# A change to a kernel

A Trainium2 kernel in Tile for eight cores. Each change is traced through the code before it is run; then its result is given, and at the end why.

## The inputs

From the reference program:

~~~python
kernel_name = 'mk_seq_postln_d1_jaxref_r8_7f47a7'
~~~

The reference program's inputs, by name, type and shape, before any split over the cores:

~~~text
L0_attn_x_BSE: bfloat16 [4, 1024, 128]
L0_attn_w_q: bfloat16 [128, 16, 64]
L0_attn_w_k: bfloat16 [128, 16, 64]
L0_attn_w_v: bfloat16 [128, 16, 64]
L0_attn_w_o: bfloat16 [128, 16, 64]
L0_ffn_W_exp: bfloat16 [128, 512]
L0_ffn_b_exp: bfloat16 [512]
L0_ffn_up_weights: bfloat16 [9, 256, 2, 2]
L0_ffn_up_bias: bfloat16 [512]
L0_ffn_down_weights: bfloat16 [9, 256, 2, 2]
L0_ffn_W_con: bfloat16 [512, 128]
L0_ffn_b_con: bfloat16 [128]
L0_ffn_down_bias: bfloat16 [128]
~~~

## The kernel

This version passes the check below.

~~~python
from contextlib import ExitStack
import concourse.bass as bass
from concourse import mybir
from concourse.libnrt import PhysicalAddress, get_dma_mask_from_physical, logical_to_physical_core_id
from concourse.masks import make_identity
BF = mybir.dt.bfloat16
F32 = mybir.dt.float32
I32 = mybir.dt.int32
ALU = mybir.AluOpType
ACT = mybir.ActivationFunctionType
AX = mybir.AxisListType
PSUM = bass.MemoryType.PSUM
EPS = 1e-5
EROOT = (0.03564453125, (128 * EPS) ** 0.5 - 0.03564453125)
RG = [list(range(8))]
def input_shard_spec():
    return {
        "L0_attn_x_BSE": (("core_a", "core_b"), None, None),
        "L0_attn_w_q": (None, "hbm", None),
        "L0_attn_w_k": (None, "hbm", None),
        "L0_attn_w_v": (None, "hbm", None),
        "L0_attn_w_o": (None, "hbm", None),
    }
def kernel(tc, ins, outs):
    nc = tc.nc
    out = outs[0]
    x = ins["L0_attn_x_BSE"]
    with ExitStack() as es:
        cst = es.enter_context(tc.tile_pool(name="cst", bufs=1))
        wrk = es.enter_context(tc.tile_pool(name="wrk", bufs=4))
        ptp = es.enter_context(tc.tile_pool(name="ptp", bufs=6))
        sps = es.enter_context(tc.tile_pool(name="sps", bufs=2, space=PSUM))
        ops = es.enter_context(tc.tile_pool(name="ops", bufs=2, space=PSUM))
        mps = es.enter_context(tc.tile_pool(name="mps", bufs=2, space=PSUM))
        def misc(name="misc", dt=F32):
            nmisc[0] += 1
            early = nmisc[0] <= 10 and nmisc[0] % 2 == 0
            return (ops if early else mps).tile([128, 512] if dt == F32 else [128, 1024], dt, name=name, tag="o" if early else "misc")
        nmisc = [0]
        ident = cst.tile([128, 128], BF, name="ident")
        make_identity(nc, ident[:])
        xk = cst.tile([128, 8, 128], BF, name="xk")
        wq = cst.tile([128, 512], BF, name="wq")
        wk = cst.tile([128, 512], BF, name="wk")
        wv = cst.tile([128, 512], BF, name="wv")
        wo = cst.tile([128, 512], BF, name="wo")
        def load_heads(eng, dst, key):
            eng.dma_start(out=dst[:], in_=ins[key][:, :, :].rearrange("e h k -> e (h k)"))
        nc.sync.dma_start(out=xk[:, 0:2, :], in_=x[0, 0:256, :].rearrange("(j p) d -> p j d", p=128))
        load_heads(nc.scalar, wk, "L0_attn_w_k")
        load_heads(nc.sync, wq, "L0_attn_w_q")
        load_heads(nc.scalar, wv, "L0_attn_w_v")
        nc.sync.dma_start(out=xk[:, 2:8, :], in_=x[0, 256:1024, :].rearrange("(j p) d -> p j d", p=128))
        load_heads(nc.sync, wo, "L0_attn_w_o")
        rank = nc.sync.partition_id()
        pid = nc.partition_id()
        par = pid % 2
        chunk = pid // 2
        other = chunk * 2 + (1 - par)
        nc.scalar.preload_act_table(ACT.Exp)
        wz = cst.tile([128, 128], BF, name="wz")
        nc.vector.memset(wz[:], 0.0)
        va = cst.tile([128, 8, 8, 65], BF, name="va")
        nc.gpsimd.memset(va[:, :, :, 64:65], 1.0)
        bw = [ins["L0_ffn_up_weights"], ins["L0_ffn_down_weights"]]
        wst = [cst.tile([128, 2, 2 ** s * 4], BF, name=f"wst{s}") for s in range(7)]
        for s in range(7):
            r = 2 ** s
            n = 64 // r
            for side in range(2):
                src = bw[side][s, bass.ds(chunk * 64, 64), :, :].rearrange("(n w) a b -> n (w a b)", w=r)
                nc.sync.dma_start(out=wst[s][:, side, :], in_=src.unsqueeze(1).to_broadcast([n, 2 * r, 4 * r]))
        w7 = cst.tile([128, 2, 2, 4], BF, name="w7")
        w8 = cst.tile([128, 2, 2, 4], BF, name="w8")
        for side in range(2):
            nc.sync.dma_start(out=w7[:, side, :, :], in_=bw[side][7, :, :, :].rearrange("(n p) a b -> p n (a b)", p=128))
            nc.sync.dma_start(out=w8[:, side, :, :], in_=bw[side][8, :, :, :].rearrange("(n p) a b -> p n (a b)", p=128))
        wexp = cst.tile([128, 128], BF, name="wexp")
        nc.sync.dma_start(out=wexp[:], in_=ins["L0_ffn_W_exp"][:, bass.ds(chunk * 128, 128)])
        wcon = cst.tile([128, 4, 128], BF, name="wcon")
        nc.sync.dma_start(out=wcon[:], in_=ins["L0_ffn_W_con"][:, :].rearrange("(c p) d -> p c d", p=128))
        bexp = cst.tile([128, 1], BF, name="bexp")
        upb = cst.tile([128, 4], BF, name="upb")
        brow = cst.tile([128, 129], BF, name="brow")
        nc.gpsimd.memset(brow[:], 0.0)
        nc.gpsimd.memset(brow[0:1, 128:129], EROOT[0])
        nc.gpsimd.memset(brow[32:33, 128:129], EROOT[1])
        with nc.allow_non_contiguous_dma(reason="small bias columns"):
            nc.sync.dma_start(out=bexp[:], in_=ins["L0_ffn_b_exp"][bass.ds(chunk * 128, 128)].rearrange("(p o) -> p o", o=1))
            nc.sync.dma_start(out=upb[:], in_=ins["L0_ffn_up_bias"][:].rearrange("(c p) -> p c", p=128))
        nc.sync.dma_start(out=brow[0:1, 0:128], in_=ins["L0_ffn_b_con"][:].rearrange("(o d) -> o d", o=1))
        nc.sync.dma_start(out=brow[1:2, 0:128], in_=ins["L0_ffn_down_bias"][:].rearrange("(o d) -> o d", o=1))
        cent = cst.tile([128, 128], BF, name="cent")
        nc.gpsimd.tensor_scalar(out=cent[:], in0=ident[:], scalar1=1.0, scalar2=-1.0 / 128, op0=ALU.mult, op1=ALU.add)
        hcent = cst.tile([128, 128], BF, name="hcent")
        nc.gpsimd.tensor_scalar(out=hcent[:], in0=ident[:], scalar1=0.5, scalar2=-1.0 / 256, op0=ALU.mult, op1=ALU.add)
        nhalf = cst.tile([128, 4], F32, name="nhalf")
        nc.gpsimd.memset(nhalf[:], -0.5)
        ones2 = cst.tile([128, 128], BF, name="ones2")
        nc.gpsimd.memset(ones2[:], 1.0)
        xT = cst.tile([128, 1024], BF, name="xT")
        qT = cst.tile([128, 4, 1024], BF, name="qT")
        kT = cst.tile([128, 4, 1024], BF, name="kT")
        def evac(eng, dst, src):
            if eng == "a":
                nc.scalar.copy(dst, src)
            else:
                nc.vector.tensor_copy(dst, src)
        def proj_x(t, eng):
            ps = misc("xtp", BF)
            for b in range(2):
                nc.tensor.transpose(ps[:, b * 128:(b + 1) * 128], xk[:, 2 * t + b, :], ident[:])
            evac(eng, xT[:, 256 * t:256 * t + 256], ps[:, 0:256])
        def proj_qk(t, w, dst, hp0, n, eng):
            ps = misc("qkp")
            for i in range(n):
                hp = hp0 + i
                nc.tensor.matmul(ps[:, i * 256:(i + 1) * 256], lhsT=w[:, hp * 128:(hp + 1) * 128], rhs=xT[:, 256 * t:256 * t + 256], start=True, stop=True)
            evac(eng, dst[:, hp0:hp0 + n, 256 * t:256 * t + 256], ps[:, 0:n * 256].rearrange("p (n q) -> p n q", n=n))
        def proj_v(j, eng):
            ps = misc("vp")
            nc.tensor.matmul(ps[:], lhsT=xT[:, j * 128:(j + 1) * 128], rhs=wv[:], start=True, stop=True)
            evac(eng, va[:, j, :, 0:64], ps[:].rearrange("p (h k) -> p h k", h=8))
        woT = cst.tile([128, 4, 128], BF, name="woT")
        def proj_wo():
            ps = misc("wop")
            for c in range(4):
                nc.tensor.matmul(ps[:, c * 128:(c + 1) * 128], lhsT=wo[:, c * 128:(c + 1) * 128], rhs=cent[:], start=True, stop=True)
            nc.vector.tensor_copy(woT[:].rearrange("p a b -> p (a b)"), ps[:])
        def projections(t):
            e = "v"
            return [
                lambda: proj_x(t, e),
                lambda: proj_qk(t, wq, qT, 0, 2, e),
                lambda: proj_qk(t, wk, kT, 0, 2, e),
                lambda: proj_v(2 * t, e),
                lambda: proj_v(2 * t + 1, e),
                lambda: proj_qk(t, wq, qT, 2, 2, e),
                lambda: proj_qk(t, wk, kT, 2, 2, e),
            ]
        class Unit:
            pass
        units = []
        for t in range(4):
            for hp in range(4):
                order = list(range(t))
                order.insert(0 if t == 1 and hp == 3 else min(t, 1), None)
                for k, jp in enumerate(order):
                    u = Unit()
                    u.t, u.hp, u.jp = t, hp, jp
                    u.diag = jp is None
                    u.first = k == 0
                    u.last = k == t
                    units.append(u)
        def s_mm(u):
            t, hp = u.t, u.hp
            ps = sps.tile([128, 2, 512], F32, name="s", tag="s")
            p = ptp.tile([128, 2, 512], BF, name="pt", tag="pt")
            def mm(dst, hh, j, q0, n):
                r0 = hh * 64
                nc.tensor.matmul(dst, lhsT=kT[r0:r0 + 64, hp, j * 128:(j + 1) * 128], rhs=qT[r0:r0 + 64, hp, q0:q0 + n], start=True, stop=True, skip_group_check=True)
            if u.diag:
                for hh in range(2):
                    mm(ps[:, hh, 0:256], hh, 2 * t, 256 * t, 256)
                for hh in range(2):
                    mm(ps[:, hh, 256:384], hh, 2 * t + 1, 256 * t + 128, 128)
                nc.scalar.activation(p[:, :, 0:384], ps[:, :, 0:384], ACT.Exp, scale=0.125)
                pm = p[:].rearrange("p h (b q) -> p h b q", q=128)[:, :, 0::2, :]
                nc.gpsimd.affine_select(out=pm, in_=pm, pattern=[[0, 2], [0, 2], [1, 128]], compare_op=ALU.is_ge, fill=0.0, base=0, channel_multiplier=-1)
            else:
                for b in range(2):
                    for hh in range(2):
                        mm(ps[:, hh, b * 256:(b + 1) * 256], hh, 2 * u.jp + b, 256 * t, 256)
                nc.scalar.activation(p[:], ps[:], ACT.Exp, scale=0.125)
            u.p = p
        rall = cst.tile([128, 4, 4, 2, 2], F32, name="rall")
        ot = [cst.tile([128, 4, 256], BF, name=f"ot{t}") for t in range(2)]
        obox = {}
        def av_mm(u):
            t, hp = u.t, u.hp
            if u.first:
                obox[(t, hp)] = ops.tile([128, 512], F32, name="o", tag="o")
            o = obox[(t, hp)][:, 0:260].rearrange("p (a b c) -> p a b c", a=2, b=2)
            blocks = []
            for hh in range(2):
                if u.diag:
                    blocks += [(0, hh, 2 * t, 0), (1, hh, 2 * t, 128), (1, hh, 2 * t + 1, 256)]
                else:
                    blocks += [(qt, hh, 2 * u.jp + b, b * 256 + qt * 128) for b in range(2) for qt in range(2)]
            for i, (qt, hh, j, c0) in enumerate(blocks):
                nc.tensor.matmul(o[:, qt, hh, :], lhsT=u.p[:, hh, c0:c0 + 128], rhs=va[:, j, 2 * hp + hh, :], start=(u.first and i == 0), stop=u.last, skip_group_check=True)
            if u.last:
                r = rall[:, t, hp, :, :]
                nc.vector.reciprocal(r, o[:, :, :, 64])
                on = wrk.tile([128, 2, 2, 64], BF, name="on", tag="on")
                nc.vector.tensor_tensor(out=on[:], in0=o[:, :, :, 0:64], in1=r.unsqueeze(3).to_broadcast([128, 2, 2, 64]), op=ALU.mult)
                u.on = on
        def o_transpose(*us):
            ps = misc("otp", BF)
            for i, u in enumerate(us):
                for qt in range(2):
                    nc.tensor.transpose(ps[:, i * 256 + qt * 128:i * 256 + (qt + 1) * 128], u.on[:, qt, :, :].rearrange("p h k -> p (h k)"), ident[:])
            t, hp, n = us[0].t, us[0].hp, len(us)
            nc.vector.tensor_copy(ot[t % 2][:, hp:hp + n, :].rearrange("p a b -> p (a b)"), ps[:, 0:n * 256])
        ysend = [cst.tile([128, 128], BF, name=f"ysend{t}") for t in range(4)]
        yrecv = [cst.tile([128, 8, 128], BF, name=f"yrecv{t}") for t in range(3)]
        ylast = cst.tile([128, 128], BF, name="ylast")
        fown = cst.tile([128, 2], BF, name="fown")
        nc.gpsimd.memset(fown[:], 0.0)
        flast = cst.tile([128, 8, 2], BF, name="flast")
        yown = [cst.tile([128, 128], F32, name=f"yown{t}") for t in range(4)]
        pre = [cst.tile([128, 129], F32, name=f"pre{t}") for t in range(4)]
        for t in range(4):
            nc.gpsimd.memset(pre[t][:, 128:129], (128 * EPS) ** 0.5)
        x1T = cst.tile([128, 512], BF, name="x1T")
        fsend = cst.tile([128, 512], BF, name="fsend")
        frecv = cst.tile([128, 8, 512], BF, name="frecv")
        fevery = cst.tile([128, 8, 512], BF, name="fevery")
        fcount = cst.tile([1, 1], I32, name="fcount")
        fm = cst.tile([128, 1], BF, name="fm")
        onec = cst.tile([128, 1], BF, name="onec")
        nc.gpsimd.memset(onec[:], 1.0)
        wsend = cst.tile([128, 260], BF, name="wsend")
        nc.gpsimd.memset(wsend[:], 0.0)
        wall = cst.tile([128, 8, 260], BF, name="wall")
        every = [cst.tile([128, 8, 128], BF, name=f"every{t}") for t in range(4)]
        for t in range(4):
            nc.vector.memset(every[t][:], 0.0)
        class Norm:
            def __init__(self, srcs):
                n = self.n = len(srcs)
                self.srcs = srcs
                self.st = wrk.tile([128, n, 6], F32, name="st", tag=f"st{n}")
                self.mv = wrk.tile([128, n, 2], F32, name="mv", tag=f"mv{n}")
                self.ve = wrk.tile([128, n], F32, name="ve", tag=f"ve{n}")
                self.rs = wrk.tile([128, n], F32, name="rs", tag=f"rs{n}")
            def stats(self, i):
                nc.vector.bn_stats(out=self.st[:, i, :], in_=self.srcs[i])
            def aggr(self, i):
                nc.vector.bn_aggr(out=self.mv[:, i, :], in_=self.st[:, i, :])
            def rstd(self):
                nc.vector.tensor_scalar_add(self.ve[:], self.mv[:, :, 1], EPS)
                nc.gpsimd.tensor_tensor(self.rs[:], self.ve[:], nhalf[:, 0:self.n], op=ALU.pow)
            def apply(self, i, dst):
                nc.vector.tensor_scalar(out=dst, in0=self.srcs[i], scalar1=self.mv[:, i, 0:1], scalar2=self.rs[:, i:i + 1], op0=ALU.subtract, op1=ALU.mult)
        class CNorm:
            def __init__(self, srcs):
                n = self.n = len(srcs)
                self.srcs = srcs
                self.sq = wrk.tile([128, n], F32, name="sq", tag=f"sq{n}")
                self.rs = wrk.tile([128, n], F32, name="rs", tag=f"rs{n}")
            def square(self, i, on_act):
                if on_act:
                    junk = wrk.tile([128, 129], BF, name="junk", tag="junka")
                    nc.scalar.activation(junk[:], self.srcs[i], ACT.Square, accum_out=self.sq[:, i:i + 1])
                else:
                    junk = wrk.tile([128, 129], BF, name="junk", tag="junkv")
                    nc.vector.scalar_tensor_tensor(out=junk[:], in0=self.srcs[i], scalar=1.0, in1=self.srcs[i], op0=ALU.mult, op1=ALU.mult, accum_out=self.sq[:, i:i + 1])
            def rstd(self):
                nc.gpsimd.tensor_tensor(self.rs[:], self.sq[:], nhalf[:, 0:self.n], op=ALU.pow)
            def apply(self, i, dst):
                nc.vector.tensor_scalar(out=dst, in0=self.srcs[i][:, 0:128], scalar1=self.rs[:, i:i + 1], scalar2=128 ** 0.5, op0=ALU.mult, op1=ALU.mult)
        def ln_stats(srcs):
            a = Norm(srcs)
            for i in range(a.n):
                a.stats(i)
            for i in range(a.n):
                a.aggr(i)
            a.rstd()
            return a
        def ln_apply(a, dsts):
            for i, d in enumerate(dsts):
                a.apply(i, d)
        with tc.collective(replica_groups=RG, shared_outs=[wall[:]] + [b[:] for b in yrecv[:3]] + [e[:] for e in every] + [frecv[:], fevery[:], ylast[:], flast[:]], sems=12) as cc:
            def bcast(dst, src, k):
                inc = cc.remote_dma_broadcast_einops(dst[:], src[:], remote_sem=cc.sems[k], repeat="R p f -> S p R f")
                cc.wait_inc(cc.sems[k], inc, acquire=[dst[:]])
            def route(arm, rank):
                phys = logical_to_physical_core_id(arm.logical - arm.logical % 8 + rank, arm.node_id_4)
                pa = PhysicalAddress.from_phys(phys, node_id=arm.node_id_4)
                return dict(pid=pa.pnc, routing_id=pa.rid, dma_engine_mask=get_dma_mask_from_physical(int(arm) % 128, phys))
            def arrivals(arm, ranks):
                me = int(arm) % 128
                base = arm.logical - arm.logical % 8
                return sum(get_dma_mask_from_physical(logical_to_physical_core_id(base + r, arm.node_id_4), me).bit_count() for r in ranks)
            def y_mm(y, t, hp):
                for qt in range(2):
                    yq = y[:, qt * 128:(qt + 1) * 128]
                    if hp is None:
                        lh = xT[:, 256 * t:256 * t + 256].rearrange("p (q two) -> p two q", two=2)[:, qt, :]
                        nc.tensor.matmul(yq, lhsT=lh, rhs=hcent[:], start=(qt == 0), stop=False, skip_group_check=True)
                    else:
                        lh = ot[t % 2][:, hp, :].rearrange("p (q two) -> p two q", two=2)[:, qt, :]
                        nc.tensor.matmul(yq, lhsT=lh, rhs=woT[:, hp, :], start=False, stop=(hp == 3), skip_group_check=True)
            def finish_t(t):
                y = misc("y")
                y_mm(y, t, None)
                for hp in range(4):
                    y_mm(y, t, hp)
                send_t(t, y)
                nc.vector.tensor_copy(yown[t][:], y[:, bass.ds(par * 128, 128)])
            def flags():
                rf = rall[:].rearrange("p t a b c -> p (t a b c)")
                g1 = wrk.tile([128, 64], F32, name="g1", tag="g1")
                g2 = wrk.tile([128, 64], F32, name="g2", tag="g2")
                nc.vector.tensor_scalar(out=g1[:], in0=rf, scalar1=1e-30, scalar2=None, op0=ALU.is_ge)
                nc.vector.scalar_tensor_tensor(out=g2[:], in0=rf, scalar=1e30, in1=g1[:], op0=ALU.is_le, op1=ALU.mult)
                nc.vector.tensor_reduce(out=fown[:, 0:1], in_=g2[:], axis=AX.X, op=ALU.min)
            def send_t(t, y):
                nc.vector.tensor_copy(ysend[t][:], y[:, bass.ds((1 - par) * 128, 128)])
                bcast(yrecv[t], ysend[t], t)
            def swap_last(y):
                nc.vector.tensor_copy(ysend[3][:], y[:, bass.ds((1 - par) * 128, 128)])
                nc.vector.tensor_copy(yown[3][:], y[:, bass.ds(par * 128, 128)])
                for arm in tc.SwitchCoreId([mybir.EngineType.Pool]):
                    peer = arm.logical % 8 ^ 1
                    cc.remote_dma(ylast[:], ysend[3][:], remote_sem=cc.sems[3], **route(arm, peer))
                    cc.wait_inc(cc.sems[3], arrivals(arm, [peer]), acquire=[ylast[:]])
                flags()
                bcast(flast, fown, 11)
            def recv_last():
                nc.vector.tensor_tensor(out=pre[3][:, 0:128], in0=yown[3][:], in1=ylast[:], op=ALU.add)
            def recv_t(t):
                nc.vector.tensor_tensor(out=pre[t][:, 0:128], in0=yown[t][:], in1=yrecv[t][:, bass.ds(other, 1), :].rearrange("p o d -> p (o d)"), op=ALU.add)
            def store(t, eng):
                ov = out[:, :, :].rearrange("b (t p two) d -> t p b (two d)", t=4, two=2)
                eng.dma_start(out=ov[t], in_=every[t][:].rearrange("p (b two) d -> p b (two d)", two=2))
            n1 = {}
            def norm1_stats():
                a = n1[0] = CNorm([pre[t][:] for t in range(3)])
                for t in range(3):
                    a.square(t, False)
                a.rstd()
            def count_flags():
                ps = misc("cnt")
                nc.tensor.matmul(ps[0:1, 0:1], lhsT=fm[:], rhs=onec[:], start=True, stop=True)
                nc.vector.tensor_copy(fcount[:], ps[0:1, 0:1])
            def exact_attention():
                qrow = cst.tile([128, 1], F32, name="qrow")
                krow = cst.tile([128, 1024], F32, name="krow")
                pen = cst.tile([128, 2, 1024], F32, name="pen")
                sf = cst.tile([128, 1024], F32, name="sf")
                pf = cst.tile([128, 1024], BF, name="pf")
                ptf = cst.tile([128, 8, 128], BF, name="ptf")
                qs = cst.tile([128, 256], BF, name="qs")
                ks = cst.tile([128, 1024], BF, name="ks")
                vs = cst.tile([128, 8, 2, 64], BF, name="vs")
                ws = cst.tile([128, 128], BF, name="ws")
                xs = cst.tile([128, 256], BF, name="xs")
                onf = cst.tile([128, 2, 64], BF, name="onf")
                otf = cst.tile([128, 128], BF, name="otf")
                yall = cst.tile([128, 4, 2, 128], F32, name="yall")
                sc = cst.tile([128, 4], F32, name="sc")
                ya = cst.tile([128, 4, 128], F32, name="ya")
                gf = cst.tile([128, 4, 512], BF, name="gf")
                gs = cst.tile([128, 5, 128], BF, name="gs")
                ofa = cst.tile([128, 512], BF, name="ofa")
                nc.gpsimd.iota(krow[:], pattern=[[1, 1024]], base=0, channel_multiplier=0, allow_small_or_imprecise_dtypes=True)
                nc.gpsimd.iota(qrow[:], pattern=[[0, 1]], base=0, channel_multiplier=2, allow_small_or_imprecise_dtypes=True)
                def rows(ap, qt):
                    return ap.rearrange("p (q two) -> p two q", two=2)[:, qt, :]
                for ti in range(4):
                    nc.vector.tensor_copy(xs[:], xT[:, bass.ds(ti * 256, 256)])
                    for qt in range(2):
                        y = misc("yf")
                        nc.tensor.matmul(y[:, 0:128], lhsT=rows(xs[:], qt), rhs=hcent[:], start=True, stop=True)
                        nc.vector.tensor_copy(yall[:, bass.ds(ti, 1), qt, :].rearrange("p o d -> p (o d)"), y[:, 0:128])
                        nc.vector.tensor_scalar(out=pen[:, qt, :], in0=krow[:], scalar1=qrow[:], scalar2=-3e38, op0=ALU.is_gt, op1=ALU.mult)
                        nc.vector.tensor_scalar(out=qrow[:], in0=qrow[:], scalar1=float(1 if qt == 0 else 255), scalar2=None, op0=ALU.add)
                    for hi in range(4):
                        nc.vector.tensor_copy(qs[:], qT[:, bass.ds(hi, 1), bass.ds(ti * 256, 256)].rearrange("p o q -> p (o q)"))
                        nc.vector.tensor_copy(ks[:], kT[:, bass.ds(hi, 1), :].rearrange("p o q -> p (o q)"))
                        nc.vector.tensor_copy(vs[:], va[:, :, bass.ds(hi * 2, 2), 0:64])
                        nc.vector.tensor_copy(ws[:], woT[:, bass.ds(hi, 1), :].rearrange("p o q -> p (o q)"))
                        for qt in range(2):
                            for hh in range(2):
                                r0 = hh * 64
                                ps = sps.tile([128, 2, 512], F32, name="s", tag="s")
                                for b in range(2):
                                    nc.tensor.matmul(ps[:, b, :], lhsT=rows(qs[r0:r0 + 64, :], qt), rhs=ks[r0:r0 + 64, b * 512:(b + 1) * 512], start=True, stop=True)
                                nc.vector.tensor_tensor(out=sf[:], in0=ps[:].rearrange("p a b -> p (a b)"), in1=pen[:, qt, :], op=ALU.add)
                                nc.vector.tensor_reduce(out=sc[:, 0:1], in_=sf[:], axis=AX.X, op=ALU.max)
                                nc.vector.tensor_scalar(out=sc[:, 1:2], in0=sc[:, 0:1], scalar1=-0.125, scalar2=None, op0=ALU.mult)
                                nc.scalar.activation(pf[:], sf[:], ACT.Exp, scale=0.125, bias=sc[:, 1:2], accum_out=sc[:, 2:3])
                                nc.vector.reciprocal(sc[:, 3:4], sc[:, 2:3])
                                pp = misc("ptp", BF)
                                for j in range(8):
                                    nc.tensor.transpose(pp[:, j * 128:(j + 1) * 128], pf[:, j * 128:(j + 1) * 128], ident[:])
                                nc.vector.tensor_copy(ptf[:].rearrange("p j q -> p (j q)"), pp[:])
                                po = misc("po")
                                for j in range(8):
                                    nc.tensor.matmul(po[:, 0:64], lhsT=ptf[:, j, :], rhs=vs[:, j, hh, :], start=(j == 0), stop=(j == 7))
                                nc.vector.tensor_scalar(out=onf[:, hh, :], in0=po[:, 0:64], scalar1=sc[:, 3:4], scalar2=None, op0=ALU.mult)
                            pt = misc("otf", BF)
                            nc.tensor.transpose(pt[:, 0:128], onf[:].rearrange("p h k -> p (h k)"), ident[:])
                            nc.vector.tensor_copy(otf[:], pt[:, 0:128])
                            y = misc("yf")
                            nc.tensor.matmul(y[:, 0:128], lhsT=otf[:], rhs=ws[:], start=True, stop=True)
                            yd = yall[:, bass.ds(ti, 1), qt, :].rearrange("p o d -> p (o d)")
                            nc.vector.tensor_tensor(out=yd, in0=y[:, 0:128], in1=yd, op=ALU.add)
                nc.vector.tensor_copy(fsend[:].rearrange("p (t d) -> p t d", t=4), yall[:, :, bass.ds(1 - par, 1), :].rearrange("p t o d -> p t (o d)"))
                bcast(frecv, fsend, 9)
                nc.vector.tensor_tensor(
                    out=ya[:],
                    in0=yall[:, :, bass.ds(par, 1), :].rearrange("p t o d -> p t (o d)"),
                    in1=frecv[:, bass.ds(other, 1), :].rearrange("p o (t d) -> p t (o d)", t=4),
                    op=ALU.add,
                )
                for ti in range(4):
                    src = ya[:, bass.ds(ti, 1), :].rearrange("p o d -> p (o d)")
                    x1b = wrk.tile([128, 128], BF, name="x1b", tag="x1b")
                    ln_apply(ln_stats([src]), [x1b[:]])
                    ps = misc("x1p", BF)
                    nc.tensor.transpose(ps[:, 0:128], x1b[:], ident[:])
                    nc.vector.tensor_copy(x1T[:, bass.ds(ti * 128, 128)], ps[:, 0:128])
                for b in range(4):
                    ps = misc("fup")
                    nc.tensor.matmul(ps[:], lhsT=wup[:, b * 128:(b + 1) * 128], rhs=x1T[:], start=True, stop=True)
                    nc.scalar.activation(gf[:, b, :], ps[:], ACT.Gelu, bias=bup[:, b:b + 1])
                for ti in range(4):
                    nc.vector.tensor_copy(gs[:, 0:4, :], gf[:, :, bass.ds(ti * 128, 128)])
                    nc.vector.tensor_copy(gs[:, 4, :], x1T[:, bass.ds(ti * 128, 128)])
                    z = misc("zf")[:, 0:128]
                    nc.tensor.matmul(z, lhsT=ones2[:], rhs=brow[:, 0:128], start=True, stop=False)
                    nc.tensor.matmul(z, lhsT=gs[:, 4, :], rhs=cent[:], start=False, stop=False)
                    for b in range(4):
                        nc.tensor.matmul(z, lhsT=gs[:, b, :], rhs=wall[:, 2 * b, 130:258], start=False, stop=(b == 3))
                    ln_apply(ln_stats([z]), [ofa[:, bass.ds(ti * 128, 128)]])
                bcast(fevery, ofa, 10)
                for t in range(4):
                    nc.vector.tensor_copy(every[t][:], fevery[:, :, t * 128:(t + 1) * 128])
                    store(t, nc.gpsimd)
            def norm1_apply(a):
                x1 = wrk.tile([128, a.n, 128], BF, name="x1b", tag=f"x1b{a.n}")
                for i in range(a.n):
                    a.apply(i, x1[:, i, :])
                a.x1 = x1
            def norm1_tr(a, t):
                ps = misc("x1p", BF)
                for i in range(a.n):
                    nc.tensor.transpose(ps[:, i * 128:(i + 1) * 128], a.x1[:, i, :], ident[:])
                nc.vector.tensor_copy(x1T[:, t * 128:(t + a.n) * 128], ps[:, 0:a.n * 128])
            kk = cst.tile([128, 2, 2, 2, 2, 2], F32, name="kk")
            prep = {}
            def ffn_prep_pool():
                eng = nc.gpsimd
                m1 = cst.tile([128, 7], F32, name="m1")
                m0 = cst.tile([128, 7], F32, name="m0")
                idx = cst.tile([128, 7], I32, name="idx")
                bit = cst.tile([128, 7], I32, name="bit")
                eng.iota(idx[:], pattern=[[0, 7]], base=0, channel_multiplier=1)
                for s in range(7):
                    eng.memset(bit[:, s:s + 1], 2 ** s)
                nc.vector.tensor_tensor(out=bit[:], in0=idx[:], in1=bit[:], op=ALU.bitwise_and)
                nc.vector.tensor_scalar(out=m1[:], in0=bit[:], scalar1=1, scalar2=None, op0=ALU.is_ge)
                nc.vector.tensor_scalar(out=m0[:], in0=bit[:], scalar1=1, scalar2=None, op0=ALU.is_lt)
                yield
                tcur = None
                for s in range(7):
                    r = 2 ** s
                    w4 = wst[s][:].rearrange("p a (w o i) -> p a o w i", o=2, i=2)
                    sel = cst.tile([128, 2, 2, r], F32, name=f"sel{s}")
                    sel1 = cst.tile([128, 2, 2, r], F32, name=f"selb{s}")
                    eng.tensor_tensor(sel[:], w4[:, :, :, :, 0], m0[:, s:s + 1].unsqueeze(2).unsqueeze(3).to_broadcast([128, 2, 2, r]), op=ALU.mult)
                    if s > 4:
                        yield
                    eng.tensor_tensor(sel1[:], w4[:, :, :, :, 1], m1[:, s:s + 1].unsqueeze(2).unsqueeze(3).to_broadcast([128, 2, 2, r]), op=ALU.mult)
                    if s > 2:
                        yield
                    eng.tensor_tensor(sel[:], sel[:], sel1[:], op=ALU.add)
                    if s > 5:
                        yield
                    if tcur is None:
                        tcur = sel[:].rearrange("p a o w -> p a (o w)")
                    else:
                        tn = cst.tile([128, 2, 2, r], BF if s == 6 else F32, name=f"tn{s}")
                        for o in range(2):
                            eng.tensor_tensor(tn[:, :, o, :], tcur, sel[:, :, o, :], op=ALU.mult)
                        tcur = tn[:].rearrange("p a o w -> p a (o w)")
                    yield
                prep["M"] = tcur
            wet = cst.tile([128, 129], BF, name="wet")
            kc = cst.tile([128, 4], F32, name="kc")
            xa = cst.tile([128, 128], F32, name="xa")
            xb = cst.tile([128, 128], BF, name="xb")
            xc = cst.tile([128, 128], F32, name="xc")
            mT = cst.tile([128, 128], BF, name="mT")
            wmean = cst.tile([128, 1], F32, name="wmean")
            bmean = cst.tile([128, 1], F32, name="bmean")
            def center_bias():
                nc.vector.tensor_reduce(out=bmean[:], in_=brow[:, 0:128], axis=AX.X, op=ALU.add)
                nc.vector.tensor_scalar(out=bmean[:], in0=bmean[:], scalar1=1.0 / 128, scalar2=None, op0=ALU.mult)
                nc.vector.tensor_scalar(out=brow[:, 0:128], in0=brow[:, 0:128], scalar1=bmean[:], scalar2=None, op0=ALU.subtract)
            def ffn_kk():
                for side in range(2):
                    for o8 in range(2):
                        a7 = w7[:, side, :, :].rearrange("p i8 (o7 i7) -> p o7 i8 i7", o7=2)
                        a8 = w8[:, side, :, o8 * 2:o8 * 2 + 2].unsqueeze(3).to_broadcast([128, 2, 2, 2])
                        nc.gpsimd.tensor_tensor(kk[:, side, o8, :, :, :], a7, a8, op=ALU.mult)
                kv = kk[:].rearrange("p a b c d e -> p a (b c) (d e)")
                nc.gpsimd.tensor_copy(kc[:].unsqueeze(2), kv[:, 1, :, bass.ds(chunk, 1)])
            def ffn_wet():
                ps = misc("wet", BF)
                nc.tensor.transpose(ps[:, 0:128], wexp[:], ident[:])
                nc.vector.tensor_copy(wet[:, 0:128], ps[:, 0:128])
                nc.vector.tensor_copy(wet[:, 128:129], bexp[:])
            def ffn_x(co):
                if co == 0:
                    nc.gpsimd.tensor_tensor(xa[:], wcon[:, 0, :], kc[:, 0:1].to_broadcast([128, 128]), op=ALU.mult)
                else:
                    dst = xb if co == 3 else xa
                    nc.gpsimd.tensor_tensor(xc[:], wcon[:, co, :], kc[:, co:co + 1].to_broadcast([128, 128]), op=ALU.mult)
                    nc.gpsimd.tensor_tensor(dst[:], xa[:], xc[:], op=ALU.add)
            def ffn_mT():
                ps = misc("mTp", BF)
                nc.tensor.transpose(ps[:, 0:128], prep["M"][:, 1, :], ident[:])
                nc.vector.tensor_copy(mT[:], ps[:, 0:128])
            def ffn_prep_send():
                ps = misc("yp")
                nc.tensor.matmul(ps[:, 0:129], lhsT=prep["M"][:, 0, :], rhs=wet[:], start=True, stop=True, skip_group_check=True)
                nc.tensor.matmul(ps[:, 130:258], lhsT=mT[:], rhs=xb[:], start=True, stop=True, skip_group_check=True)
                nc.vector.tensor_copy(wsend[:, 0:129], ps[:, 0:129])
                nc.vector.tensor_reduce(out=wmean[:], in_=ps[:, 130:258], axis=AX.X, op=ALU.add)
                nc.vector.tensor_scalar(out=wmean[:], in0=wmean[:], scalar1=1.0 / 128, scalar2=None, op0=ALU.mult)
                nc.vector.tensor_scalar(out=wsend[:, 130:258], in0=ps[:, 130:258], scalar1=wmean[:], scalar2=None, op0=ALU.subtract)
                bcast(wall, wsend, 4)
            wup = cst.tile([128, 512], BF, name="wup")
            bup = cst.tile([128, 4], F32, name="bup")
            bupb = cst.tile([128, 4], BF, name="bupb")
            dg = cst.tile([128, 16, 128], BF, name="dg")
            def ffn_prep_dg(co):
                kv = kk[:].rearrange("p a b c d e -> p a (b c) (d e)")
                for ci in range(4):
                    nc.vector.tensor_scalar(out=dg[:, co * 4 + ci, :], in0=ident[:], scalar1=kv[:, 0, co, ci:ci + 1], scalar2=None, op0=ALU.mult)
            def ffn_prep_all():
                kv = kk[:].rearrange("p a b c d e -> p a (b c) (d e)")
                wpair = wall[:].rearrange("p (c two) f -> p c two f", two=2)[:, :, 0, :]
                ps = misc("wupp")
                for co in range(4):
                    for ci in range(4):
                        nc.tensor.matmul(ps[:, co * 128:(co + 1) * 128], lhsT=wall[:, 2 * ci, 0:128], rhs=dg[:, co * 4 + ci, :], start=(ci == 0), stop=(ci == 3))
                nc.vector.tensor_copy(wup[:], ps[:])
                tb = cst.tile([128, 4, 4], F32, name="tb")
                nc.vector.tensor_tensor(out=tb[:], in0=kv[:, 0, :, :], in1=wpair[:, :, 128].unsqueeze(1).to_broadcast([128, 4, 4]), op=ALU.mult)
                tb2 = cst.tile([128, 4], F32, name="tb2")
                nc.vector.reduce_sum(out=tb2[:], in_=tb[:], axis=AX.X)
                nc.vector.tensor_tensor(out=bup[:], in0=tb2[:], in1=upb[:], op=ALU.add)
                nc.vector.tensor_copy(bupb[:], bup[:])
            def up_bias(b0, n, ps):
                w = bupb[:, b0:b0 + n].unsqueeze(2).to_broadcast([128, n, ps.shape[-1] // n])
                nc.tensor.matmul(ps, lhsT=ident[:], rhs=w, start=True, stop=False, skip_group_check=True)
            def up(b, ps, x1, first):
                nc.tensor.matmul(ps, lhsT=wup[:, b * 128:(b + 1) * 128], rhs=x1, start=first, stop=True, skip_group_check=True)
            def down(z, g, t):
                nc.tensor.matmul(z, lhsT=ones2[:], rhs=brow[:], start=True, stop=False, skip_group_check=True)
                z = z[:, 0:128]
                nc.tensor.matmul(z, lhsT=x1T[:, t * 128:(t + 1) * 128], rhs=cent[:], start=False, stop=False, skip_group_check=True)
                for b in range(4):
                    nc.tensor.matmul(z, lhsT=g[:, b * 128:(b + 1) * 128], rhs=wall[:, 2 * b, 130:258], start=False, stop=(b == 3), skip_group_check=True)
            def ship(ts):
                for arm in tc.SwitchCoreId([mybir.EngineType.Pool]):
                    r = arm.logical % 8
                    for t in ts:
                        if r:
                            cc.remote_dma(every[t][:, r, :], every[t][:, 0, :], remote_sem=cc.sems[5 + t], **route(arm, 0))
                        else:
                            cc.wait_inc(cc.sems[5 + t], arrivals(arm, range(1, 8)), acquire=[every[t][:, 1:8, :]])
            events = {}
            def later(step, *fs):
                events.setdefault(step, []).extend(fs)
            def warm(n):
                for _ in range(n):
                    nc.tensor.matmul(wps[:, 0, 0:128], lhsT=wz[:], rhs=wz[:], start=True, stop=True, skip_group_check=True)
            LAG = 3
            ENG = {mybir.EngineType.PE, mybir.EngineType.Activation, mybir.EngineType.DVE, mybir.EngineType.Pool}
            with tc.manual_schedule(engines=ENG):
                gen = ffn_prep_pool()
                done = []
                wps = sps.tile([128, 2, 512], F32, name="s", tag="s")
                A, V = "a", "v"
                warm(14)
                proj_x(0, V)
                warm(4)
                proj_qk(0, wk, kT, 0, 1, V)
                proj_qk(0, wq, qT, 0, 1, A)
                proj_qk(0, wq, qT, 1, 1, A)
                proj_qk(0, wk, kT, 1, 1, V)
                later(0, lambda: proj_qk(0, wq, qT, 2, 2, A), lambda: proj_qk(0, wk, kT, 2, 2, V))
                later(1, lambda: proj_x(1, V), lambda: proj_v(0, V))
                later(2, lambda: proj_v(1, A))
                later(3, lambda: proj_qk(1, wq, qT, 0, 2, A), lambda: proj_qk(1, wk, kT, 0, 2, V))
                later(4, lambda: proj_v(2, V))
                later(5, lambda: proj_v(3, A))
                later(6, lambda: proj_qk(1, wq, qT, 2, 2, V))
                later(7, lambda: proj_qk(1, wk, kT, 2, 2, A))
                later(8, lambda: proj_x(2, V))
                later(9, lambda: proj_qk(2, wq, qT, 0, 2, A))
                later(10, lambda: proj_qk(2, wk, kT, 0, 2, V))
                later(11, proj_wo)
                later(12, lambda: proj_v(4, A))
                later(13, lambda: proj_v(5, V))
                later(14, lambda: finish_t(0))
                later(15, lambda: proj_qk(2, wq, qT, 2, 2, V))
                later(16, lambda: proj_qk(2, wk, kT, 2, 2, V))
                later(19, lambda: proj_x(3, V))
                later(20, lambda: proj_qk(3, wq, qT, 0, 2, V))
                later(21, lambda: finish_t(1))
                later(22, lambda: proj_qk(3, wk, kT, 0, 2, V))
                later(24, lambda: proj_v(6, V))
                later(26, lambda: proj_v(7, V))
                later(28, lambda: proj_qk(3, wq, qT, 2, 2, V))
                later(29, lambda: proj_qk(3, wk, kT, 2, 2, V))
                later(30, lambda: finish_t(2))
                later(34, lambda: [recv_t(t) for t in range(3)], norm1_stats)
                later(36, lambda: norm1_apply(n1[0]))
                later(39, lambda: norm1_tr(n1[0], 0))
                for k in range(24):
                    later(k, lambda: next(gen, None))
                later(16, ffn_kk)
                later(23, ffn_wet)
                for co in range(4):
                    later(19 + co, lambda co=co: ffn_x(co))
                later(25, ffn_mT)
                later(27, ffn_prep_send)
                for co in range(4):
                    later(30 + co, lambda co=co: ffn_prep_dg(co))
                later(33, center_bias)
                later(34, ffn_prep_all)
                for i in range(len(units)):
                    s_mm(units[i])
                    if i >= LAG:
                        av_mm(units[i - LAG])
                    for f in events.pop(i, []):
                        f()
                    if i >= LAG + 2 and units[i - LAG - 2].last:
                        done.append(units[i - LAG - 2])
                        if done[-1].t == 3 or len(done) == 2:
                            o_transpose(*done)
                            done.clear()
                assert not events, sorted(events)
                gt = [cst.tile([128, 512], BF, name=f"gt{t}") for t in range(4)]
                n = len(units)
                def up_t(t, ps):
                    for b in range(4):
                        up(b, ps[:, b * 128:(b + 1) * 128], x1T[:, t * 128:(t + 1) * 128], False)
                def gelu(g, ps):
                    nc.scalar.activation(g, ps, ACT.Gelu)
                av_mm(units[n - 3])
                o_transpose(units[n - 5])
                av_mm(units[n - 2])
                nc.scalar.preload_act_table(ACT.Gelu)
                y = misc("y")
                y_mm(y, 3, None)
                for hp in range(2):
                    y_mm(y, 3, hp)
                s1 = sps.tile([128, 2, 512], F32, name="s", tag="s")
                av_mm(units[n - 1])
                s2 = sps.tile([128, 2, 512], F32, name="s", tag="s")
                y_mm(y, 3, 2)
                up_bias(0, 4, s1[:, 0, :])
                up_t(0, s1[:, 0, :])
                gelu(gt[0][:], s1[:, 0, :])
                o_transpose(units[n - 1])
                up_bias(0, 4, s2[:, 0, :])
                y_mm(y, 3, 3)
                swap_last(y)
                up_t(1, s2[:, 0, :])
                gelu(gt[1][:], s2[:, 0, :])
                up_bias(0, 4, s1[:, 1, :])
                up_t(2, s1[:, 1, :])
                gelu(gt[2][:], s1[:, 1, :])
                zs = []
                for t in range(2):
                    zs.append(ops.tile([128, 512], F32, name="z", tag="o")[:, 0:129])
                    down(zs[t], gt[t], t)
                zs.append(misc("z")[:, 0:129])
                down(zs[2], gt[2], 2)
                a2 = CNorm(zs[0:2])
                a2.square(0, True)
                a2.square(1, True)
                a22 = CNorm(zs[2:3])
                a22.square(0, True)
                recv_last()
                a1 = CNorm([pre[3][:]])
                a1.square(0, False)
                a1.rstd()
                a2.rstd()
                a22.rstd()
                s3 = sps.tile([128, 2, 512], F32, name="s", tag="s")
                for h in range(2):
                    up_bias(2 * h, 2, s3[:, h, 0:256])
                wps = sps.tile([128, 2, 512], F32, name="s", tag="s")
                warm(10)
                norm1_apply(a1)
                norm1_tr(a1, 3)
                for b in range(4):
                    up(b, s3[:, b // 2, b % 2 * 128:(b % 2 + 1) * 128], x1T[:, 384:512], False)
                for h in range(2):
                    gelu(gt[3][:, h * 256:(h + 1) * 256], s3[:, h, 0:256])
                for t in range(2):
                    a2.apply(t, every[t][:, 0, :])
                a22.apply(0, every[2][:, 0, :])
                ship(range(3))
                nc.vector.tensor_reduce(out=fm[:], in_=flast[:, :, 0], axis=AX.X, op=ALU.min)
                z3 = ops.tile([128, 512], F32, name="z", tag="o")
                down(z3[:, 0:129], gt[3], 3)
                count_flags()
                a3 = CNorm([z3[:, 0:129]])
                a3.square(0, True)
                a3.rstd()
                a3.apply(0, every[3][:, 0, :])
                ship([3])
            with tc.If(rank == 0):
                for t in range(4):
                    store(t, nc.sync)
            okv = nc.values_load(fcount[0:1, 0:1], engines=ENG, min_val=0, max_val=128)
            with tc.If(okv < 128, preferred_fallthrough_block=False):
                exact_attention()
~~~

## The check

Each version is built for the chip and then run in the instruction-level simulator with its race detector on. The run must end, and the outputs must be finite and agree with the reference within bounds. A version can fail by a data race, a semaphore race, a deadlock, NaN or inf, wrong values, a read of memory that it has not written, or a refusal by the build. The simulator fills memory that was never written with NaN and refuses most reads of bytes that still belong to an earlier tile. Tile gives a tile its slot at its first write; tiles of one tag take their slots in the order in which the code first writes them, while other ready work may be reordered; a deadlock over slots is found when the kernel is built.

## Change 1, to the kernel above

~~~diff
--- before.py
+++ after.py
@@ -196,7 +196,7 @@
                 nc.vector.tensor_tensor(out=on[:], in0=o[:, :, :, 0:64], in1=r.unsqueeze(3).to_broadcast([128, 2, 2, 64]), op=ALU.mult)
                 u.on = on
         def o_transpose(*us):
-            ps = misc("otp", BF)
+            ps = misc("otp", BF) if us[0].t == 0 else obox[(us[0].t, us[0].hp)][:, 260:388].bitcast(BF)
             for i, u in enumerate(us):
                 for qt in range(2):
                     nc.tensor.transpose(ps[:, i * 256 + qt * 128:i * 256 + (qt + 1) * 128], u.on[:, qt, :, :].rearrange("p h k -> p (h k)"), ident[:])
@@ -634,7 +634,7 @@
                         f()
                     if i >= LAG + 2 and units[i - LAG - 2].last:
                         done.append(units[i - LAG - 2])
-                        if done[-1].t == 3 or len(done) == 2:
+                        if done[-1].t > 0 or len(done) == 2:
                             o_transpose(*done)
                             done.clear()
                 assert not events, sorted(events)
~~~

### Trace

1. Hunk one: in `o_transpose`, `ps` stays `misc("otp", BF)` for t = 0. For t > 0 it becomes columns 260:388 of the attention accumulator of that (t, hp), tag "o" in pool `ops`, viewed as BF. Hunk two: in the unit loop, `done[-1].t > 0` makes units of t = 1 and 2 transpose singly; before, they were paired. Buffers touched: `obox` tiles, `ot`, the "misc" and "o" slots. No semaphore changes in the text.

2. Shape and space. The tile is `[128, 512]` F32, one 2 KiB bank. Columns 260:388 are bytes 1040 to 1552, giving 256 bf16 columns. `o` uses 0:260 as 2·2·65, ending at byte 1040, so nothing overlaps. Is n ever 2 for t > 0? For t = 0 all four units are last, and the pairs (0,1), (2,3) empty `done` at i = 6 and 8. After that each unit is handed over alone. The tail calls pass one unit each. So i = 0 and the widest slice is 0:256, which fits.

3. Operand rules. The transpose reads bf16 `u.on` and writes a bf16 view, so dtypes match. By the Trainium skill's PSUM page, 2-byte transpose outputs go out as whole 4-byte words, correct for unit step, even runs and 4-byte alignment. The starts are bytes 1040 and 1296, each run is 128 elements, both aligned. DVE may read bf16 from PSUM. The `.bitcast` method's body is not printed; the shape it must give is 256 columns, as `ps[:, 0:n * 256]` needs.

4. Does the transpose wipe a sum still in use? The same page says such a transpose clears the written bits of the bank, though not the data. For (1,0), units 4 and 5: `av_mm` runs at i = 7 and 8, `o_transpose` at i = 10. No later matmul accumulates into that tile. The final reads of `o`, the reciprocal and the multiply into `on`, precede the transposes because those read `u.on`. The next tile in the slot starts with `start=(u.first and i == 0)`, which clears the bank again. Bits are therefore harmless.

5. Can PE and DVE meet in that bank? The transposes wait for `on`, whose producer is the last DVE reader of `o`; `nc.vector.tensor_copy(ot[t % 2]...` then waits for both transposes through the tile. No other access to that bank falls between. The following accumulator lies in the other slot's bank.

6. Slots of "o", bufs = 2, now held until the copy into `ot`. t = 1: (1,0) is first written at i = 7, (1,1) at i = 9, (1,2) at i = 11. The transpose of (1,0) is at i = 10, before i = 11. For a last unit at index L, the transpose comes at L + 5, and the tile two later begins at L + 6 for t = 1, L + 7 for t = 2 and L + 8 for t = 3. At the boundary, (1,3) ends at 11 and transposes at 16; (2,1), its slot successor, begins with unit 15 at i = 18. (2,3) ends at 23, transposes at 28; (3,1) starts with unit 28 at i = 31. Every release is earlier in the written order of PE and DVE, so no circular wait arises.

7. The tail: `o_transpose(units[n - 5])`, unit 35 = (3,2), follows `av_mm(units[n - 3])`, which writes (3,3) in the other slot. `o_transpose(units[n - 1])` follows `av_mm(units[n - 1])`. The z tiles come after both, so each finds a slot whose last copy is already issued.

8. Are the early `misc` choices shifted? There are 5 calls before the loop, 2 at step 0, 2 at step 1 and 1 at step 2: these first 10 all come before the first `o_transpose` at i = 6. Removed later calls cannot alter the parity choice.

9. `ot` reuse: (2,0) now transposes at i = 19 rather than 22, into `ot[0]`. Its reader for t = 0 is `finish_t(0)` at step 14, already past. `finish_t(1)` at 21 follows (1,3) at 16; `finish_t(2)` at 30 follows (2,3) at 28. `ot[1]` for t = 3 is first rewritten at i = 32, after 21. All values are written before use.

10. No fault remains. The riskiest access is the transpose into a bank holding attention sums; it is closed by the dependence on `u.on` and by `stop=u.last`. The small doubt is the unseen handling of the bf16 view. The forecast is a pass.

Verdict before the run: it passes the check (chance of passing: 86 in 100).

### Result

The version passed the check.

## Why change 1 passed

A near version deadlocked:

~~~text
concourse.bass_interp.DeadlockException: Deadlock detected!
Tile o_429 (needed by I-430, InstMatmult from kernel.py::191) is waiting for a slot of tag 'o' (without tag= or offset=, a tile's tag is its name) of pool 'ops' (bufs=2); all of that tag's slots are held by o_371, o_404.
If the tiles on a line above must be live at the same time, raise bufs= for their tag or give some of them another tag.
Core 0, ins I-431, InstMatmult from kernel.py::191 deadlocked waiting for instruction I-430, InstMatmult from kernel.py::191 to start in instruction I-431
[cut]
~~~

From that version to this one:

~~~diff
--- before.py
+++ after.py
@@ -196,9 +196,11 @@
                 nc.vector.tensor_tensor(out=on[:], in0=o[:, :, :, 0:64], in1=r.unsqueeze(3).to_broadcast([128, 2, 2, 64]), op=ALU.mult)
                 u.on = on
-        def o_transpose(u):
-            ps = obox[(u.t, u.hp)][:, 260:388].bitcast(BF)
-            for qt in range(2):
-                nc.tensor.transpose(ps[:, qt * 128:(qt + 1) * 128], u.on[:, qt, :, :].rearrange("p h k -> p (h k)"), ident[:])
-            nc.vector.tensor_copy(ot[u.t % 2][:, u.hp, :], ps)
+        def o_transpose(*us):
+            ps = misc("otp", BF) if us[0].t == 0 else obox[(us[0].t, us[0].hp)][:, 260:388].bitcast(BF)
+            for i, u in enumerate(us):
+                for qt in range(2):
+                    nc.tensor.transpose(ps[:, i * 256 + qt * 128:i * 256 + (qt + 1) * 128], u.on[:, qt, :, :].rearrange("p h k -> p (h k)"), ident[:])
+            t, hp, n = us[0].t, us[0].hp, len(us)
+            nc.vector.tensor_copy(ot[t % 2][:, hp:hp + n, :].rearrange("p a b -> p (a b)"), ps[:, 0:n * 256])
         ysend = [cst.tile([128, 128], BF, name=f"ysend{t}") for t in range(4)]
         yrecv = [cst.tile([128, 8, 128], BF, name=f"yrecv{t}") for t in range(3)]
@@ -574,4 +576,5 @@
             with tc.manual_schedule(engines=ENG):
                 gen = ffn_prep_pool()
+                done = []
                 wps = sps.tile([128, 2, 512], F32, name="s", tag="s")
                 A, V = "a", "v"
@@ -631,5 +634,8 @@
                         f()
                     if i >= LAG + 2 and units[i - LAG - 2].last:
-                        o_transpose(units[i - LAG - 2])
+                        done.append(units[i - LAG - 2])
+                        if done[-1].t > 0 or len(done) == 2:
+                            o_transpose(*done)
+                            done.clear()
                 assert not events, sorted(events)
                 gt = [cst.tile([128, 512], BF, name=f"gt{t}") for t in range(4)]
~~~

The easiest place to break is the lifetime of the two "o" slots. A transpose written into its own accumulator keeps that slot until the copy into `ot`, and the loop calls `o_transpose` two trips after the last `av_mm`, behind that trip's `av_mm(units[i - LAG])`.

For t = 0 every head pair is one unit. Accumulators (0,0), (0,1) and (0,2) are first written at i = 3, 4 and 5, while the transpose of (0,0) comes at i = 5, after the matmul of (0,2). The near version put that transpose in `obox[(u.t, u.hp)]` for every t. The matmul then waits for a slot that only later PE work frees. The message reports the wait: `o_429` waits while `o_371` and `o_404` hold both slots. By the written order these are (0,2), (0,0) and (0,1): only `av_mm` names a tile "o", and (0,2) is the first accumulator that needs a slot still held.

`misc("otp", BF) if us[0].t == 0` removes that hold: the t = 0 tile ends at the multiply into `on`.

For t > 0 the transpose comes at L + 5, and the tile two later begins at L + 6 or later: 10 before 11, 12 before 13, 14 before 15, 16 before 18.

The deciding rule comes from the message and the stated Tile rule: a first write needs a free slot. Under `manual_schedule` PE, which is listed in `ENG`, keeps the written order, so the transpose of (0,0) does not go ahead of the waiting matmul.

The trace in hindsight. The forecast was right. Step 6 decided it by counting transpose trips against the next use of each slot; recounted, its stated trips hold. Its general "L + 6 for t = 1" is wrong for (1,3), L = 11: the tile two later begins at 18, L + 7, as its own boundary figures show. Its "L + 7 for t = 2" is likewise wrong for (2,3), L = 23: (3,1) begins at 31, L + 8. Both errors leave more room, so the conclusion stands.

Step 10 says the riskiest access is "closed by the dependence on `u.on` and by `stop=u.last`". The dependence on `u.on` closes it; the PSUM page says setting `last_mm`, the flag `stop` likely sets, has no observable effect.

The trace never counted why t = 0 must keep `misc`, the case that deadlocked nearby. The pass settles that the build accepts the bf16 view, left open in step 3; chip behaviour is not run.

To carry over. When a later result is put into the spare columns of a rotating PSUM accumulator, count for the shortest group whether the last use comes before the first write of the tile that needs the same slot, in the engine's written order.
